# Moving the row-sum, reciprocal and normalise steps of an attention block one block later, beside the spreading of the maxima

A Trainium2 kernel in raw Bass, reviewed for correctness before it was run.

## The reference

~~~python
import numpy as np
import jax
import jax.numpy as jnp
def _softmax(x, axis=-1):
    return jax.nn.softmax(x, axis=axis)
def _gelu(x):
    return jax.nn.gelu(x, approximate=True)
def _silu(x):
    return jax.nn.silu(x)
def _sigmoid(x):
    return jax.nn.sigmoid(x)
def _layernorm(x, axis=-1, eps=1e-5):
    m = jnp.mean(x, axis=axis, keepdims=True)
    v = jnp.var(x, axis=axis, keepdims=True)
    return (x - m) / jnp.sqrt(v + eps)
def _scatter_add(tgt, idx, src, axis=0):
    return tgt.at[idx].add(src)
def _segment_sum(src, seg, n):
    return jax.ops.segment_sum(src, seg, n)
kernel_name = 'mk_conv_seq_d1_conv_nchw64_aabca4'
def setup_inputs(seed: int = 0):
    np.random.seed(seed)
    _w = jnp.asarray
    def _rec_inputs():
        import jax
        import jax.numpy as jnp
        _gk = jax.random.key(seed)
        x = -0.0009438 + 1 * jax.random.normal(jax.random.fold_in(_gk, 1), (2, 64, 96, 96), jnp.float32)
        return x
    x = _rec_inputs()
    def _L0_conv_setup():
        import jax, jax.numpy as jnp
        import numpy as np
        from jax import lax
        EPS = 1e-05
        def group_norm1(x, g, b):
            mu = jnp.mean(x, axis=(1, 2, 3), keepdims=True)
            var = jnp.var(x, axis=(1, 2, 3), keepdims=True)
            xn = (x - mu) * lax.rsqrt(var + EPS)
            return xn * g[None, :, None, None] + b[None, :, None, None]
        def dwconv(x, w, b):
            C = x.shape[1]
            k = w.shape[-1]
            p = k // 2
            out = lax.conv_general_dilated(x, w, (1, 1), [(p, p), (p, p)], dimension_numbers=('NCHW', 'OIHW', 'NCHW'), feature_group_count=C)
            return out + b[None, :, None, None]
        def conv1x1(x, w, b):
            return jnp.einsum('oc,bchw->bohw', w, x) + b[None, :, None, None]
        key = jax.random.key(seed)
        ks = jax.random.split(key, 10)
        B, C, H, W = (2, 64, 96, 96)
        s = 0.05
        return {'x': jax.random.normal(ks[0], (B, C, H, W), jnp.float32), 'n1_g': jnp.ones((C,), jnp.float32), 'n1_b': jnp.zeros((C,), jnp.float32), 'w3': jax.random.normal(ks[1], (C, 1, 3, 3), jnp.float32) * s, 'b3': jnp.zeros((C,), jnp.float32), 'w5': jax.random.normal(ks[2], (C, 1, 5, 5), jnp.float32) * s, 'b5': jnp.zeros((C,), jnp.float32), 'w7': jax.random.normal(ks[3], (C, 1, 7, 7), jnp.float32) * s, 'b7': jnp.zeros((C,), jnp.float32), 'gate_w': jax.random.normal(ks[4], (C, C), jnp.float32) * s, 'gate_b': jnp.zeros((C,), jnp.float32), 'proj_w': jax.random.normal(ks[5], (C, C), jnp.float32) * s, 'proj_b': jnp.zeros((C,), jnp.float32), 'n2_g': jnp.ones((C,), jnp.float32), 'n2_b': jnp.zeros((C,), jnp.float32), 'q_w': jax.random.normal(ks[6], (C, C), jnp.float32) * s, 'q_b': jnp.zeros((C,), jnp.float32), 'k_w': jax.random.normal(ks[7], (C, C), jnp.float32) * s, 'k_b': jnp.zeros((C,), jnp.float32), 'v_w': jax.random.normal(ks[8], (C, C), jnp.float32) * s, 'v_b': jnp.zeros((C,), jnp.float32)}
    _L0_conv_all = _L0_conv_setup()
    _L0_conv_in = {k: v for k, v in _L0_conv_all.items() if k in ('n1_g', 'n1_b', 'w3', 'b3', 'w5', 'b5', 'w7', 'b7', 'gate_w', 'gate_b', 'proj_w', 'proj_b', 'n2_g', 'n2_b', 'q_w', 'q_b', 'k_w', 'k_b', 'v_w', 'v_b', )}
    del _L0_conv_all
    return {
        "x": x,
        "L0_conv_n1_g": _L0_conv_in["n1_g"],
        "L0_conv_n1_b": _L0_conv_in["n1_b"],
        "L0_conv_w3": _L0_conv_in["w3"],
        "L0_conv_b3": _L0_conv_in["b3"],
        "L0_conv_w5": _L0_conv_in["w5"],
        "L0_conv_b5": _L0_conv_in["b5"],
        "L0_conv_w7": _L0_conv_in["w7"],
        "L0_conv_b7": _L0_conv_in["b7"],
        "L0_conv_gate_w": _L0_conv_in["gate_w"],
        "L0_conv_gate_b": _L0_conv_in["gate_b"],
        "L0_conv_proj_w": _L0_conv_in["proj_w"],
        "L0_conv_proj_b": _L0_conv_in["proj_b"],
        "L0_conv_n2_g": _L0_conv_in["n2_g"],
        "L0_conv_n2_b": _L0_conv_in["n2_b"],
        "L0_conv_q_w": _L0_conv_in["q_w"],
        "L0_conv_q_b": _L0_conv_in["q_b"],
        "L0_conv_k_w": _L0_conv_in["k_w"],
        "L0_conv_k_b": _L0_conv_in["k_b"],
        "L0_conv_v_w": _L0_conv_in["v_w"],
        "L0_conv_v_b": _L0_conv_in["v_b"],
    }
def reference(x, L0_conv_n1_g, L0_conv_n1_b, L0_conv_w3, L0_conv_b3, L0_conv_w5, L0_conv_b5, L0_conv_w7, L0_conv_b7, L0_conv_gate_w, L0_conv_gate_b, L0_conv_proj_w, L0_conv_proj_b, L0_conv_n2_g, L0_conv_n2_b, L0_conv_q_w, L0_conv_q_b, L0_conv_k_w, L0_conv_k_b, L0_conv_v_w, L0_conv_v_b):
    import jax
    import jax.numpy as jnp
    def _L0_conv_ref(x, n1_g, n1_b, w3, b3, w5, b5, w7, b7, gate_w, gate_b, proj_w, proj_b, n2_g, n2_b, q_w, q_b, k_w, k_b, v_w, v_b):
        import jax, jax.numpy as jnp
        import numpy as np
        from jax import lax
        EPS = 1e-05
        def group_norm1(x, g, b):
            mu = jnp.mean(x, axis=(1, 2, 3), keepdims=True)
            var = jnp.var(x, axis=(1, 2, 3), keepdims=True)
            xn = (x - mu) * lax.rsqrt(var + EPS)
            return xn * g[None, :, None, None] + b[None, :, None, None]
        def dwconv(x, w, b):
            C = x.shape[1]
            k = w.shape[-1]
            p = k // 2
            out = lax.conv_general_dilated(x, w, (1, 1), [(p, p), (p, p)], dimension_numbers=('NCHW', 'OIHW', 'NCHW'), feature_group_count=C)
            return out + b[None, :, None, None]
        def conv1x1(x, w, b):
            return jnp.einsum('oc,bchw->bohw', w, x) + b[None, :, None, None]
        B, C, H, W = x.shape
        h = group_norm1(x, n1_g, n1_b)
        f = dwconv(h, w3, b3) + dwconv(h, w5, b5) + dwconv(h, w7, b7)
        g = jax.nn.sigmoid(conv1x1(f, gate_w, gate_b))
        x = x + conv1x1(f * g, proj_w, proj_b)
        h = group_norm1(x, n2_g, n2_b)
        N = H * W
        q = conv1x1(h, q_w, q_b).reshape(B, C, N).transpose(0, 2, 1)
        k = conv1x1(h, k_w, k_b).reshape(B, C, N)
        v = conv1x1(h, v_w, v_b).reshape(B, C, N).transpose(0, 2, 1)
        scale = C ** (-0.5)
        attn = jax.nn.softmax(jnp.einsum('bnc,bcm->bnm', q, k) * scale, axis=-1)
        out = jnp.einsum('bnm,bmc->bnc', attn, v)
        out = out.transpose(0, 2, 1).reshape(B, C, H, W)
        return x + out
    def _gn(v, G=32, eps=1e-5):
        B_, C_, H_, W_ = v.shape
        g = v.reshape(B_, G, C_ // G, H_, W_)
        m = jnp.mean(g, axis=(2, 3, 4), keepdims=True)
        s = jnp.var(g, axis=(2, 3, 4), keepdims=True)
        return ((g - m) / jnp.sqrt(s + eps)).reshape(v.shape)
    def _ln_c(v, eps=1e-6):
        m = jnp.mean(v, axis=1, keepdims=True)
        s = jnp.var(v, axis=1, keepdims=True)
        return (v - m) / jnp.sqrt(s + eps)
    def _ln_t(v, eps=1e-5):
        m = jnp.mean(v, axis=-1, keepdims=True)
        s = jnp.var(v, axis=-1, keepdims=True)
        return (v - m) / jnp.sqrt(s + eps)
    def _to_tokens(v):
        B_, C_, H_, W_ = v.shape
        return v.reshape(B_, C_, H_ * W_).transpose(0, 2, 1)
    def _from_tokens(t, like):
        B_, C_, H_, W_ = like.shape
        return t.transpose(0, 2, 1).reshape(B_, C_, H_, W_)
    x = _L0_conv_ref(x, L0_conv_n1_g, L0_conv_n1_b, L0_conv_w3, L0_conv_b3, L0_conv_w5, L0_conv_b5, L0_conv_w7, L0_conv_b7, L0_conv_gate_w, L0_conv_gate_b, L0_conv_proj_w, L0_conv_proj_b, L0_conv_n2_g, L0_conv_n2_b, L0_conv_q_w, L0_conv_q_b, L0_conv_k_w, L0_conv_k_b, L0_conv_v_w, L0_conv_v_b)
    return x
_drawn_inputs = setup_inputs
def setup_inputs(seed=0):
    import zlib
    import numpy as np
    out = dict(_drawn_inputs(seed))
    spreads = {'L0_conv_n1_g': (1.0, 0.6),
     'L0_conv_n1_b': (0.0, 0.8),
     'L0_conv_b3': (0.0, 0.365),
     'L0_conv_b5': (0.0, 0.359),
     'L0_conv_b7': (0.0, 0.417),
     'L0_conv_gate_b': (0.0, 0.8),
     'L0_conv_proj_b': (0.0, 0.1),
     'L0_conv_n2_g': (1.0, 0.6),
     'L0_conv_n2_b': (0.0, 0.1),
     'L0_conv_q_b': (0.0, 0.8),
     'L0_conv_k_b': (0.0, 0.8),
     'L0_conv_v_b': (0.0, 0.1)}
    factors = {'L0_conv_gate_w': 6.101, 'L0_conv_q_w': 5.974, 'L0_conv_k_w': 5.855}
    for name, (base, spread) in spreads.items():
        noise = np.random.default_rng([zlib.crc32(name.encode()), seed]).standard_normal(out[name].shape)
        drawn = base * np.exp(spread * noise) if base else spread * noise
        out[name] = jnp.asarray(drawn.astype(out[name].dtype))
    for name, factor in factors.items():
        out[name] = (out[name] * factor).astype(out[name].dtype)
    return out
~~~

## The kernel before

This version passed the check below.

Parts that the change does not touch are left out, as marked.

~~~python
from contextlib import ExitStack
import numpy as np
import concourse.bass as bass
from concourse import mybir
F32 = mybir.dt.float32
F16 = mybir.dt.float16
ALU = mybir.AluOpType
ACT = mybir.ActivationFunctionType
AX = mybir.AxisListType
RMAX = bass.bass_isa.ReduceOp.max
B, C, H, W = 2, 64, 96, 96
P = 128
N = H * W
HR = H // 2
NHALF = HR * W
EPS = 1e-5
CH = 512
HCH = CH // 2
NCH = NHALF // CH
NBLK = N // CH
NPAIR = N // (2 * P)
NQT = CH // P
NVIS = NQT * NCH
GP = 4
NG = NPAIR // GP
NSLOT = 10
H_ACT, H_DVE = 2, 3
KW = 7
PAD = KW // 2
WINDOWS, GRP = 4, 32
WROWS = H // WINDOWS
WIN = WROWS + 2 * PAD
BIAS_ROW = WIN
XW = W + 2 * PAD
GROUPS, COLS = 4, 4
NK = C // GROUPS
NSET = NK // COLS
WN = WINDOWS * W
TAP_COLS = NK * KW
BAND_ROWS = 4
BAND_GROUPS = WROWS // BAND_ROWS
K_ROWS = KW + 1
AHEAD = 4
RESTART = 24
LASTS = NBLK - 1
NDUMP = NPAIR // 2
FOLD_AFTER = (2, 4, 6)
NFOLD = len(FOLD_AFTER)
NORMALIZE_AFTER = 15
CHAIN = 8
RECS = 8
QK_TOP = 2.0 ** 14
ROUNDING = 1.0 + 2.0 ** -10
ONE = 2.0 ** 14
M_ROW = 1.0 / (ONE * 64)
def program(nc, x, x_rows, conv_w, per_row, per_channel, matrices, matrices_t, out):
    with ExitStack() as ctx:
        def sb(name, shape, dt=F32):
            return ctx.enter_context(nc.sbuf_tensor(name, shape, dt))
        def sem(name):
            return ctx.enter_context(nc.semaphore(name))
        def flat(t):
            return t.rearrange("p a b -> p (a b)")
        f_dram = nc.dram_tensor("f_scratch", (B, C, N), F32, kind="Internal").ap()
        ident = sb("ident", [P, P])
        ident16 = sb("ident16", [P, P], F16)
        ones = sb("ones", [P, P])
        prm = sb("prm", [P, 7])
        G2, B2, GB, PB, VB, QB, KB = range(7)
# ... lines 70 to 74 left out
        WG, WP, WV, WQ, WK = range(5)
# ... lines 76 to 80 left out
        N_XR, N_BANDS = B * NK * WINDOWS * XW, TAP_COLS * WROWS
        N_E, N_Q = NSLOT * 2 * CH, NHALF
        N_SMALL = 4 * CH
        N_QK = N_E + N_SMALL
# ... lines 85 to 87 left out
        E = arena[:, 0:N_E].rearrange("p (t s c) -> p t s c", s=NSLOT, t=2)
# ... lines 89 to 91 left out
        QQ = arena[:, N_QK:N_QK + N_Q].bitcast(F16).rearrange("p (h n) -> p h n", h=2)
        KK = arena[:, N_QK + N_Q:N_QK + 2 * N_Q].bitcast(F16).rearrange("p (h n) -> p h n", h=2)
        x1 = arena[:, N_QK + 2 * N_Q:N_QK + 2 * N_Q + NHALF]
        N_QS = 2 * 3 * CH // 2
        arena2 = sb("arena2", [P, N_QS + 5 * CH])
        evac = arena2[:, 0:2 * GROUPS * WN].rearrange("p (s g n) -> p s g n", s=2, g=GROUPS)
        QS = arena2[:, 0:N_QS].bitcast(F16).rearrange("p (s k c) -> p s k c", s=2, k=3)
        accA = arena2[:, N_QS:N_QS + 4 * CH].rearrange("p (s c) -> p s c", s=2)
        accB = arena2[:, N_QS + 4 * CH:N_QS + 5 * CH]
        N_SHIFT, N_W = WROWS * GRP, GROUPS * TAP_COLS
# ... lines 102 to 119 left out
        QM = sb("QM", [P, 2, CH], F16)
        KD = sb("KD", [P, (NCH // 2 + 1) * 2 * P + NCH // 2 * CH], F16)
# ... lines 122 to 131 left out
        V = vals[:].rearrange("p (t h c) -> p t h c", h=2, c=C)
        T = E[:, 0, 0:4, :]
        TD = E[:, 0, 4:8, :]
        gs = E[:, 1, 0:4, :]
        QH, QL, KH, KL = QQ[:, 0, :], QQ[:, 1, :], KK[:, 0, :], KK[:, 1, :]
        ps = ctx.enter_context(nc.psum_tensor("ps", [P, 8, CH], F32))
        S_BANK, MX_BANK, ACC_BANK = 0, 4, 6
        SUM_BANK = MX_BANK
        GS_PAIRS = 4
        STAT_BANK = 3
        STAT1_BANK = (7, 3)
        PROJ_BANK = 2
# ... lines 144 to 212 left out
        rs_copied = sem("rs_copied")
        rec_ready = sem("rec_ready")
        folded = sem("folded")
        acc_copied = sem("acc_copied")
        pv_folded = sem("pv_folded")
        xst_biased = sem("xst_biased")
        twice_ready = sem("twice_ready")
# ... lines 220 to 222 left out
        QK_CHUNKS = [(0, 0)] + [(1, c) for c in range(NCH)] + [(0, c) for c in range(1, NCH)]
        ITEMS = QK_CHUNKS + [(2, g) for g in range(NCH)]
        LOOK = 3
        LATE = 2
        ITEM_BANK = (2, 3, 6)
        FIRST_MX = (0, 4)
        def looks_after(i):
            each = len(ITEMS) - LOOK - LATE
            return range(min(max(0, i - LOOK), each) * NVIS // each, min(max(0, i + 1 - LOOK), each) * NVIS // each)
        BESIDE = 2 * NSET - 2
        def conv_bank(s):
            return 4 if s >= BESIDE else 4 * (s % 2)
        def blk(b, j):
            return NBLK * b + j
        def slot_of(n, p):
            return (NPAIR * n + p) % NSLOT
        def by_difference(p):
            return p in (2, 3) or p >= GP and p % CHAIN not in (0, 3)
        def difference_cols(chunk):
            if chunk % 2:
                return slice(0, CH)
            return slice(2 * P, 4 * P) if chunk == 0 else slice(P, 3 * P)
        def kd_cols(chunk):
            first = chunk // 2 * (2 * P + CH) + chunk % 2 * 2 * P
            at = difference_cols(chunk)
            return slice(first, first + at.stop - at.start)
        def is_seeded(j, p):
            return p >= GP and not by_difference(p) and not (j and p == RESTART)
        def seeds_in(j, p):
            return sum(is_seeded(j, q) for q in range(p))
        def seeds_before(b, j, p):
            whole = b * (seeds_in(0, NPAIR) + (NBLK - 1) * seeds_in(1, NPAIR))
            if j:
                whole += seeds_in(0, NPAIR) + (j - 1) * seeds_in(1, NPAIR)
            return whole + seeds_in(j, p)
        def pair0(b, j):
            return NPAIR * blk(b, j)
        def dumped_block(b, j):
            return LASTS * b + j
        def dumps_before(b, j, g):
            return 16 * (NDUMP // 2 * dumped_block(b, j) + g // 2)
        def folds_before(d, i):
            return 16 * (NFOLD * d + i)
        block = ctx.enter_context(nc.Block())
        @block.sync
        def _(sp):
            def load_x(b):
                for h in (0, 1):
                    sp.dma_start(xs[C * h:C * h + C, :], x[b, :, h * NHALF:(h + 1) * NHALF]).then_inc(x_ready, 16)
            def load_x_chunk(b, c):
# ... lines 273 to 332 left out
            def pixels(at, half, h):
                return bass.ds(at + half * NHALF + h * HCH, HCH)
            def attend(b, i, par, store, queries=True, max_queries=True):
                n = blk(b, 2 * i + par)
                here, after, before = i * CH, (i + 1) * CH, (i - 1) * CH
# ... lines 338 to 353 left out
            def store_out(b, i, at, par):
                sp.wait_ge(o_ready, blk(b, 2 * i + par) + 2)
                for h in (0, 1):
                    sp.dma_start(out[b, :, pixels(at, par, h)], ot[C * h:C * h + C, par, :]
# ... lines 358 to 386 left out
            for par in (0, 1):
                sp.wait_ge(o_stored[par], 32 * (B * NBLK // 2 + 1))
        @block.gpsimd
        def _(pool):
            band = shifts[0:K_ROWS, :, :]
            nc.gpsimd.memset(band, 0.0).then_inc(pool_step, 1)
            nc.gpsimd.memset(ident[:], 0.0).then_inc(pool_step, 1)
            nc.gpsimd.memset(ones[:], 1.0).then_inc(const_ready, 1)
            nc.gpsimd.memset(flat(wT[:]), 0.0).then_inc(const_ready, 1)
            nc.gpsimd.memset(flat(wnat), 0.0).then_inc(const_ready, 1)
# ... lines 397 to 426 left out
            def first_a(n):
                a, z = slot_of(n, 0), slot_of(n, 2)
                pool.wait_ge(e_ready, NPAIR * n + 5)
                if n >= 2:
                    pool.wait_ge(rs_ready, n - 1)
                nc.gpsimd.tensor_tensor(accA[:, n % 2, :], E[:, 0, a:a + 2, :].rearrange("p s c -> p (s c)"),
                                        E[:, 0, z:z + 2, :].rearrange("p s c -> p (s c)"), ALU.add).then_inc(adda_free, 4)
            def dump(b, j, g):
# ... lines 435 to 441 left out
                else:
                    if d:
                        pool.wait_ge(dumped[k], dumps_before(b, j, g))
                    if d >= 2:
                        pool.wait_ge(folded, folds_before(d - 1, 0))
                    pool.dma_start(accD[:, d % 2, k, :], E[:, 1, at:at + 2, :].rearrange("p s c -> p (s c)")
                                   ).then_inc(dumped[k], 16)
            def fold_dumps(b, j, i):
                n, d = blk(b, j), dumped_block(b, j)
                if i == 0:
                    for k in (0, 1):
                        pool.wait_ge(dumped[k], dumps_before(b, j + 1, 0))
                    pool.dma_start(accD[:, d % 2, 0, :], accD[:, d % 2, 1, :], accum_op=ALU.add).then_inc(folded, 16)
                elif i == 1:
                    pool.wait_ge(folded, folds_before(d, 1))
                    pool.wait_ge(adda_free, NSLOT + NPAIR * (n + 1))
                    pool.dma_start(accA[:, n % 2, :], accD[:, d % 2, 0, :], accum_op=ALU.add).then_inc(folded, 16)
                else:
                    pool.wait_ge(folded, folds_before(d, 2))
                    pool.dma_start(accA[:, n % 2, 0:CH], accA[:, n % 2, CH:2 * CH], accum_op=ALU.add).then_inc(folded, 16)
            def fold_values(b, j):
                n = blk(b, j)
                pool.wait_ge(acc_copied, n + 1)
                pool.dma_start(pvc[:, 0, :, :], pvc[:, 1, :, :], accum_op=ALU.add).then_inc(pv_folded, 16)
            def total(b):
                n = blk(b, LASTS)
                pool.wait_ge(adda_free, NSLOT + NPAIR * (n + 1))
                pool.wait_ge(folded, folds_before(LASTS * (b + 1), 0))
                nc.gpsimd.tensor_tensor(accS[:], accA[:, n % 2, 0:CH], accA[:, n % 2, CH:2 * CH], ALU.add).then_inc(halves_added, 1)
                pool.wait_ge(halves_added, b + 1)
                pool.wait_ge(accb_out, b + 1)
                nc.gpsimd.tensor_tensor(accS[:], accS[:], accB[:], ALU.add).then_inc(sum_ready, 1)
            def finish(b, j):
                n = blk(b, j)
                pool.wait_ge(rec_ready, RECS * (n + 1))
                nc.gpsimd.tensor_tensor(pvt[:], pvs, rec[:], ALU.mult).then_inc(norm_done, 1)
                done = (b * (NBLK // 2) + j // 2) * 32
                pool.wait_ge(norm_done, n + 1)
                pool.wait_ge(xst_biased, dumped_block(b, j) + 1)
                pool.wait_ge(o_stored[j % 2], done + 32)
                nc.gpsimd.tensor_tensor(ot[:, j % 2, :], pvt[:], xst[:, j % 2, :], ALU.add).then_inc(o_ready, 1)
            def attend(b, j):
                n = blk(b, j)
                for g in range(NDUMP):
                    if g == 1:
                        first_a(n)
                    elif g:
                        add_a(n, g)
                    if j < LASTS:
                        dump(b, j, g)
                    if j and g in FOLD_AFTER:
                        fold_dumps(b, j - 1, FOLD_AFTER.index(g))
                    if j and g == 3:
                        fold_values(b, j - 1)
                    if j and g == NORMALIZE_AFTER:
                        finish(b, j - 1)
            for b in range(B):
                for c in range(NCH):
                    pool.wait_ge(sig_ready, NCH * b + c + 1)
                    at = f[:, c * CH:(c + 1) * CH]
                    nc.gpsimd.tensor_tensor(at, at, gs[:, c % 3, :], ALU.mult).then_inc(fg_ready, 1)
                pool.wait_ge(spread_ready, b + 1)
                nc.gpsimd.partition_all_reduce(reach[:], spread[:], P, RMAX).then_inc(reach_ready, 1)
                def low_of_queries(c, chunk):
                    n = 2 * NCH * b + c
                    cols = slice(chunk * CH, (chunk + 1) * CH)
                    pool.wait_ge(t_ready, n + 1)
                    pool.wait_ge(hi_ready, n + 1)
                    nc.gpsimd.tensor_tensor(QL[:, cols], T[:, c % 4, :], QH[:, cols], ALU.subtract).then_inc(lo_ready, 1)
                def keys_and_differences(c, chunk):
# ... lines 512 to 519 left out
                    if chunk % 2 == 0:
                        by_pair = "p (k i) -> p k i"
                        own = slice(0, 2) if chunk == 0 else slice(0, 4, 3)
                        cols = slice(chunk * CH, (chunk + 1) * CH)
                        nc.gpsimd.tensor_tensor(KL[:, cols].rearrange(by_pair, k=GP)[:, own, :],
                                                T[:, c % 4, :].rearrange(by_pair, k=GP)[:, own, :],
                                                KH[:, cols].rearrange(by_pair, k=GP)[:, own, :], ALU.subtract)
                def low_of_differences(c, chunk):
                    at = difference_cols(chunk)
# ... lines 529 to 531 left out
                for c, (which, chunk) in enumerate(QK_CHUNKS):
                    if which:
                        keys_and_differences(c, chunk)
                    if c and QK_CHUNKS[c - 1][0]:
                        low_of_differences(c - 1, QK_CHUNKS[c - 1][1])
                    if not which:
                        low_of_queries(c, chunk)
                for j in range(NBLK):
                    attend(b, j)
                if b + 1 < B:
                    total(b)
        @block.scalar
        def _(act):
            act.sem_inc(e_ready, 1)
            def exponentials(n, p):
# ... lines 547 to 551 left out
                if m >= NSLOT:
                    was, q = divmod(m - NSLOT, NPAIR)
                    b, j = divmod(was, NBLK)
                    if j < LASTS:
                        act.wait_ge(dumped[q // 2 % 2], dumps_before(b, j, q // 2) + 16)
                    else:
                        act.wait_ge(addb_free, NPAIR * b + q + 1)
                nc.scalar.activation(E[:, :, slot_of(n, p), :],
                                     ps[:, S_BANK + 2 * buf:S_BANK + 2 * buf + 2, :],
                                     ACT.Exp, scale=bnd[:, 6:7]).then_inc(e_ready, 1)
            def move_pv(n):
                act.wait_ge(pv_free, NSLOT + NPAIR * (n + 1))
                if n:
                    act.wait_ge(rs_ready, n)
                nc.scalar.activation(pvc.rearrange("p r h c -> p r (h c)"), ps[:, ACC_BANK:ACC_BANK + 2, :], ACT.Copy
                                     ).then_inc(acc_copied, 1)
            def add_bias(b, j):
                done = (b * (NBLK // 2) + j // 2) * 32
                act.wait_ge(xst_ready[j % 2], done + 32)
                nc.scalar.activation(xst[:, j % 2, :], xst[:, j % 2, :], ACT.Identity, bias=prm[:, VB:VB + 1]
                                     ).then_inc(xst_biased, 1)
            def copy_row_sums(n, bank):
                act.wait_ge(rs_ready, n + 1)
                if n:
                    act.wait_ge(rec_ready, RECS * n)
                    act.wait_ge(norm_done, n)
                nc.scalar.activation(flat(fin), ps[:, bank, :], ACT.Copy).then_inc(rs_copied, 1)
            def widen_maxima(n):
                act.wait_ge(m4_done, n + 1)
                if n:
                    act.wait_ge(mb_ready, n)
                nc.scalar.activation(negm[:], m4[:].unsqueeze(2).to_broadcast([P, NQT, C]), ACT.Copy, scale=-M_ROW
                                     ).then_inc(nm_ready, 1)
            def place_maxima(n):
                act.wait_ge(mb_ready, n + 1)
                nc.scalar.activation(QS[:, n % 2, 2, :].rearrange("p (q r i) -> p r q i", q=NQT, r=2),
                                     ps[:, S_BANK:S_BANK + 2, 0:NQT * C].rearrange("p r (q i) -> p r q i", q=NQT), ACT.Copy
                                     ).then_inc(m_ready, 1)
            def seed(b, j, p):
                n = blk(b, j)
                act.wait_ge(m_ready, n + 1)
                act.wait_ge(e_ready, NPAIR * n + p)
                at = S_BANK + 2 * (p % 2)
                nc.scalar.activation(ps[:, at:at + 2, :], QS[:, n % 2, 2, :].unsqueeze(1).to_broadcast([P, 2, CH]), ACT.Copy,
                                     scale=ONE * C).then_inc(seeded, 1)
            def attend(b, j):
                n = blk(b, j)
                for p in range(NPAIR):
                    if p == NPAIR - 1 and j + 1 < NBLK:
                        place_maxima(n + 1)
                    exponentials(n, p)
                    if p == RESTART - 1 and j:
                        copy_row_sums(n - 1, S_BANK)
                    if p == NPAIR - 3 and j + 1 < NBLK:
                        widen_maxima(n + 1)
                    if p + 2 < NPAIR and is_seeded(j, p + 2):
                        seed(b, j, p + 2)
                    if p == 1 and j:
                        move_pv(n - 1)
                    if p == RESTART + 2 and j:
                        add_bias(b, j - 1)
            def root(n):
                act.wait_ge(var_ready, n + 1)
                nc.scalar.activation(var[:, 1:2], var[:, 0:1], ACT.Sqrt).then_inc(root_ready, 1)
            def scale_rows(b, k):
                at = xr[:, b, k, :, PAD:PAD + W]
                nc.scalar.activation(at, at, ACT.Identity, bias=aff1[:, b, 1, k:k + 1], scale=aff1[:, b, 0, k:k + 1]
                                     ).then_inc(rows_scaled, 1)
            def take_bands(i):
                act.wait_ge(bands_ps, i + 1)
                nc.scalar.activation(bands[:, :, BAND_ROWS * i:BAND_ROWS * i + BAND_ROWS].rearrange("p m r -> p r m"),
                                     ps[:, i, 0:BAND_ROWS * TAP_COLS].rearrange("p (r m) -> p r m", r=BAND_ROWS), ACT.Copy
                                     ).then_inc(bands_out, 1)
            for i in range(BAND_GROUPS):
                take_bands(i)
# ... lines 627 to 631 left out
            for b in range(B):
# ... lines 633 to 635 left out
                for c in range(NCH):
# ... lines 637 to 642 left out
                    if b and c == 1:
                        move_pv(blk(b, 0) - 1)
                    if b and c == 6:
                        copy_row_sums(blk(b, 0) - 1, MX_BANK + 1)
                if b == 0:
                    act.wait_ge(conv_ps, BESIDE + 1)
                    act.wait_ge(f_out[BESIDE % 2], 16 * COLS * (BESIDE // 2))
                    nc.scalar.activation(evac[:, BESIDE % 2, :, :], ps[:, 4:8, 0:WN], ACT.Copy).then_inc(conv_out, 1)
                act.wait_ge(x1_spread, b + 1)
                nc.scalar.activation(spread[:, 1:2], spread[:, 1:2], ACT.Sqrt).then_inc(spread_ready, 1)
# ... lines 653 to 658 left out
                for i, (which, chunk) in enumerate(ITEMS):
# ... lines 660 to 662 left out
                    if which == 2:
                        act.wait_ge(v_ps, NCH * b + chunk + 1)
                        nc.scalar.activation(vals[:, chunk * CH:(chunk + 1) * CH], ps[:, bank, :], ACT.Copy).then_inc(v_out, 1)
                    else:
                        n = 2 * NCH * b + i
# ... lines 668 to 686 left out
        def _(dve):
# ... lines 688 to 694 left out
            def row_masks():
# ... lines 696 to 699 left out
                chain(nc.vector.tensor_scalar(edges[:, 0:2], edges[:, 0:2], -1.0, 1.0, ALU.mult, ALU.add))
                nc.vector.tensor_scalar(core[:], ones[:], edges[:, 2:3], None, ALU.mult).then_inc(core_ready, 1)
            def joint_kernel():
                dve.wait_ge(cw_in, 16)
# ... lines 704 to 790 left out
            def sums_out(b):
# ... lines 792 to 795 left out
                dve.wait_ge(accb_out, b + 1)
            def reciprocals(n, k):
                dve.wait_ge(rs_copied, n + 1)
                if n:
                    dve.wait_ge(norm_done, n)
                at = slice(k * HCH // RECS, (k + 1) * HCH // RECS)
                nc.vector.reciprocal(rec[:, at], rsum[:, at]).then_inc(rec_ready, 1)
            def normalize(n):
                dve.wait_ge(rec_ready, RECS * (n + 1))
                dve.wait_ge(o_ready, n + 1)
                nc.vector.tensor_tensor(pvt[:], pvs, rec[:], ALU.mult).then_inc(norm_done, 1)
            def write_out(b, j):
                n = blk(b, j)
                done = (b * (NBLK // 2) + j // 2) * 32
                dve.wait_ge(norm_done, n + 1)
                dve.wait_ge(xst_ready[j % 2], done + 32)
                dve.wait_ge(o_stored[j % 2], done + 32)
                nc.vector.scalar_tensor_tensor(out=ot[:, j % 2, :], in0=pvt[:], scalar=prm[:, VB:VB + 1],
                                               in1=xst[:, j % 2, :], op0=ALU.add, op1=ALU.add).then_inc(o_ready, 1)
            def attend(b, j):
                n = blk(b, j)
                for p in range(NPAIR):
                    if p < NPAIR - AHEAD:
                        if j + 1 < NBLK:
                            if j:
                                reduce_halves(NVIS * (n + 1) + AHEAD + p, AHEAD + p)
                            else:
                                v = p + p // 8
                                reduce_halves(NVIS * (n + 1) + v, v)
                    elif j + 2 < NBLK:
                        v = p - (NPAIR - AHEAD)
                        reduce_halves(NVIS * (n + 2) + v, v)
                    if j == LASTS and p + 1 < NPAIR:
                        add_b(b, n, p + 1)
                    if j == 0 and p < NPAIR - AHEAD and p % 8 == 7:
                        reduce_halves(NVIS * (n + 1) + p + p // 8 + 1, p + p // 8 + 1)
                    if p == NPAIR - AHEAD - 1 and j + 1 < NBLK:
                        maxima(n + 1)
                    if j:
                        if RESTART <= p < RESTART + RECS:
                            reciprocals(n - 1, p - RESTART)
                if j == LASTS:
                    sums_out(b)
            joint_kernel()
            dve.wait_ge(const_ready, 4)
            row_masks()
            nc.vector.tensor_tensor(twice[:], ident[:, 0:C], ident[:, C:P], ALU.add).then_inc(twice_ready, 1)
            row_stats(0)
            row_norm(0)
            for k in range(NSET):
                mask_rows(k)
            row_stats(1)
            take_convolved(0)
            row_norm(1)
            nc.vector.tensor_copy(ident16[:], ident[:]).then_inc(const_ready, 1)
            weight_norms()
            for s in range(1, BESIDE):
                take_convolved(s)
            for b in range(B):
# ... lines 855 to 858 left out
                for c in range(NCH):
# ... lines 860 to 863 left out
                    if b and c == NCH - 1:
                        dve.wait_ge(xst_ready[LASTS % 2], 32 * (NBLK // 2) * b)
                    at = x1[:, c * CH:(c + 1) * CH]
                    nc.vector.scalar_tensor_tensor(out=at, in0=ps[:, PROJ_BANK + c % 2, :], scalar=prm[:, PB:PB + 1],
# ... lines 868 to 883 left out
                norm(B + b, G2, B2)
                def normalize_x1(first, last):
                    at = slice(first * CH, last * CH)
                    nc.vector.tensor_scalar(f[:, at], x1[:, at], aff[:, 0:1], aff[:, 1:2], ALU.mult, ALU.add).then_inc(h_dve, 1)
# ... lines 888 to 912 left out
            n = blk(B - 1, NBLK - 1)
            dve.wait_ge(rs_ready, n + 1)
            dve.wait_ge(norm_done, n)
            nc.vector.reciprocal(rec[:], ps[:, MX_BANK + 1, 0:HCH]).then_inc(rec_ready, RECS)
            dve.wait_ge(rec_ready, RECS * (n + 1))
            dve.wait_ge(o_ready, n + 1)
            nc.vector.tensor_tensor(pvt[:], ps[:, MX_BANK + 1, HCH:CH], rec[:], ALU.mult).then_inc(norm_done, 1)
            write_out(B - 1, NBLK - 1)
        @block.tensor
        def _(pe):
            pe.sem_inc(pv_free, NSLOT)
            def stats(n, of, bank=STAT_BANK, between=None):
                pe.wait_ge(st_in, n + 1)
                nc.tensor.matmul(ps[:, bank, 0:2], of[:], mv[:], start=True, stop=True).then_inc(st_ps, 1)
                if between is not None:
                    between()
                pe.wait_ge(st_in, n + 2)
                nc.tensor.matmul(ps[:, bank, 2:3], of[:], dev[:, 1:2], start=True, stop=True).then_inc(st_ps, 1)
            def scores(b, j, p, peers):
                par = j % 2
# ... lines 933 to 963 left out
            def max_half(t, half, qt, kc, bank):
                rows = slice(C * t, C * t + C)
                for h in (0, 1):
                    a = nc.tensor.matmul(ps[C * h:C * h + C, bank + t, :], QM[rows, half, qt * P + C * h:qt * P + C * h + C],
                                         KH[rows, kc * CH:(kc + 1) * CH], start=True, stop=True)
                return a
            def max_scores(half, qt, kc, bank):
                max_half(0, half, qt, kc, bank)
# ... lines 972 to 976 left out
            def spread_maxima(n):
                pe.wait_ge(nm_ready, n + 1)
                for q in range(NQT):
                    for r in (0, 1):
                        rows = slice(C * r, C * r + C)
                        for h in (0, 1):
                            a = nc.tensor.matmul(ps[C * h:C * h + C, S_BANK + r, q * C:(q + 1) * C], negm[rows, q, :],
                                                 ident16[rows, rows], start=True, stop=True)
                a.then_inc(mb_ready, 1)
            def row_sums_of_parts(n, bank):
                pe.wait_ge(accb_out, B)
                for h in (0, 1):
                    nc.tensor.matmul(ps[C * h:C * h + C, bank, 0:HCH], ones[:, 0:C],
                                     accB[:, h * HCH:(h + 1) * HCH], start=True, stop=False)
                pe.wait_ge(adda_free, NSLOT + NPAIR * (n + 1))
                for k in (0, 1):
                    for h in (0, 1):
                        at = k * CH + h * HCH
                        nc.tensor.matmul(ps[C * h:C * h + C, bank, 0:HCH], ones[:, 0:C],
                                         accA[:, n % 2, at:at + HCH], start=False, stop=(k == 1))
                pe.wait_ge(acc_copied, n + 1)
                value_sums(bank, (0, 1))
            def value_sums(bank, parts):
                for r in parts:
                    for h in (0, 1):
                        a = nc.tensor.matmul(ps[C * h:C * h + C, bank, HCH:CH], twice[:], pvc[:, r, h, :],
                                             start=(r == 0), stop=(r == parts[-1]), skip_group_check=True)
                a.then_inc(rs_ready, 1)
            def row_sums(b, j, bank):
                n = blk(b, j)
                if j < LASTS:
                    pe.wait_ge(folded, folds_before(dumped_block(b, j) + 1, 0))
                    pe.wait_ge(pv_folded, 16 * (dumped_block(b, j) + 1))
                    sums, parts = accA[:, n % 2, :], (0,)
                else:
                    pe.wait_ge(sum_ready, b + 1)
                    pe.wait_ge(acc_copied, n + 1)
                    sums, parts = accS[:], (0, 1)
                for h in (0, 1):
                    nc.tensor.matmul(ps[C * h:C * h + C, bank, 0:HCH], ones[:, 0:C],
                                     sums[:, h * HCH:(h + 1) * HCH], start=True, stop=True)
                value_sums(bank, parts)
            def attend(b, i, par, first=False, looks=2):
                j = 2 * i + par
                n = blk(b, j)
                n0 = pair0(b, j)
                staged = (b * NCH + i + par + 1) * 64
                max_staged = (b * NCH + i + par + 1) * 32
                ahead_staged = (b * NCH + i + 2) * 32
                def visit(p, t):
                    if p < NPAIR - AHEAD:
                        if looks:
                            look(t, 1 - par, NVIS * (n + 1) + p + (p // 8 if first else AHEAD))
                    elif looks == 2:
                        look(t, par, NVIS * (n + 2) + p - (NPAIR - AHEAD))
                def following(p):
                    q = p + 2
                    if q < NPAIR:
                        if q == RESTART and not first:
                            pe.wait_ge(rs_copied, n)
                        scores(b, j, q, n0 + p + 1)
                    elif looks:
                        if q == NPAIR:
                            pe.wait_ge(m_ready, n + 2)
                            pe.wait_ge(qs_in[1 - par], staged)
                        scores(b, j + 1, q - NPAIR, n0 + p + 1)
                if looks:
                    pe.wait_ge(qm_in[1 - par], max_staged)
                for p in range(NPAIR):
                    if p == NPAIR - AHEAD and looks == 2:
                        pe.wait_ge(qm_in[par], ahead_staged)
                    if first or p > 1:
                        visit(p, 0)
                        following(p)
                        visit(p, 1)
                    elif p == 0:
                        visit(0, 0)
                        following(0)
                        visit(0, 1)
                        following(1)
                        visit(1, 0)
                    if p == RESTART - 3 and not first:
                        pe.wait_ge(e_ready, n0 + p + 3)
                        row_sums(b, j - 1, S_BANK)
                    if p == NPAIR - 3 and looks:
                        pe.wait_ge(e_ready, n0 + p + 3)
                        spread_maxima(n + 1)
                    if first and looks and p < NPAIR - AHEAD and p % 8 == 7:
                        for t in (0, 1):
                            look(t, 1 - par, NVIS * (n + 1) + p + p // 8 + 1)
                    if p == 0 and not first:
                        pe.wait_ge(acc_copied, n)
                    weigh(n, p)
                    if p == 0 and not first:
                        visit(1, 1)
            pe.wait_ge(shifts_ready, 1)
            pe.wait_ge(wsum_ready, 1)
            for i in range(BAND_GROUPS):
                for k in range(BAND_ROWS):
                    for g in range(GROUPS):
                        a = nc.tensor.matmul(ps[GRP * g:GRP * g + GRP, i, k * TAP_COLS:(k + 1) * TAP_COLS],
                                             shifts[0:K_ROWS, BAND_ROWS * i + k, :], wsum[0:K_ROWS, g * TAP_COLS:(g + 1) * TAP_COLS],
                                             start=True, stop=True, tile_position=(0, GRP * g))
                a.then_inc(bands_ps, 1)
            for bank in (BAND_GROUPS, BAND_GROUPS + 1):
                nc.tensor.matmul(ps[:, bank, 0:GROUPS * TAP_COLS], shifts[0:K_ROWS, 0:P // GRP, :].rearrange("p r i -> p (r i)"),
                                 wsum[0:K_ROWS, :], start=True, stop=True)
            pe.wait_ge(core_ready, 1)
            stats(0, core, STAT1_BANK[0])
            pe.wait_ge(bands_out, BAND_GROUPS)
            def convolve(b, q, taps=range(KW)):
# ... lines 1088 to 1092 left out
                for dx in taps:
                    for g in range(GROUPS):
                        rows = slice(GRP * g, GRP * g + GRP)
                        for h in range(COLS):
                            k = COLS * q + h
                            a = nc.tensor.matmul(
                                ps[GRP * h:GRP * h + WROWS, conv_bank(s) + g, 0:WN].rearrange("p (w x) -> p w x", x=W),
                                bands[rows, k * KW + dx, :], xr[rows, b, k, :, dx:dx + W],
# ... lines 1101 to 1116 left out
            for b in range(B):
                if b:
                    pe.wait_ge(e_ready, pair0(b, 0) + 1)
                def gate(c):
# ... lines 1121 to 1123 left out
                    nc.tensor.matmul(ps[:, c % 2, :], wT[:, WG, :], f[:, c * CH:(c + 1) * CH], start=True,
                                     stop=True).then_inc(gate_ready, 1)
                pe.wait_ge(f_in, 16 * 2 * NSET * (b + 1))
                gate(0)
                gate(1)
                for c in range(NCH):
# ... lines 1130 to 1137 left out
                    nc.tensor.matmul(ps[:, PROJ_BANK + c % 2, :], wT[:, WP, :], f[:, c * CH:(c + 1) * CH], start=True,
                                     stop=True).then_inc(proj_ready, 1)
                    if b == 0 and c < KW:
                        convolve(1, NSET - 2, (c,))
# ... lines 1142 to 1147 left out
                def block0_maxima(c):
# ... lines 1149 to 1153 left out
                    if c >= 2:
                        pe.wait_ge(mx_free, 2 * (NVIS * blk(b, 0) + c))
                    max_scores(0, qt, kc, FIRST_MX[c % 2])
                if b:
                    pe.wait_ge(rs_copied, NBLK * b)
                for i, (which, chunk) in enumerate(ITEMS):
                    if i == 2 and b == 0:
# ... lines 1161 to 1173 left out
                    else:
# ... lines 1175 to 1178 left out
                        nc.tensor.matmul(ps[:, bank, :], wT[:, WQ + which, :], f[:, chunk * CH:(chunk + 1) * CH], start=True,
                                         stop=True).then_inc(qk_ps, 1)
                    for c in looks_after(i):
                        block0_maxima(c)
                spread_maxima(blk(b, 0))
                pe.wait_ge(qs_in[0], 64 * (NCH * b + 1))
                pe.wait_ge(v_out, NCH * (b + 1))
                pe.wait_ge(m_ready, blk(b, 0) + 1)
                pe.wait_ge(lo_ready, 2 * NCH * (b + 1))
                scores(b, 0, 0, None)
# ... lines 1189 to 1197 left out
def kernel(**inputs):
# ... lines 1199 to 1203 left out
    columns = [np.tile(raw[n], 2)[:, None] for n in both]
# ... lines 1205 to 1230 left out
    for name, a in given.items():
        arrays[f"in_{name}"] = a = np.ascontiguousarray(a)
        args.append(nc.dram_tensor(f"in_{name}", a.shape, mybir.dt.from_np(a.dtype), kind="ExternalInput").ap())
    out = nc.dram_tensor("out", (B, C, N), F32, kind="ExternalOutput").ap()
# ... lines 1235 to 1238 left out
~~~

## The change

The softmax denominators and value sums of a query block were formed in the middle of the next block. There they interrupted the score pipeline and forced pair `RESTART` to run without a seed. For every block but the last two of a batch, the new `late_sums` forms them at the end of the next block, in the unused upper columns of the two score banks that already hold the spread maxima. ScalarE copies them with `copy_late_sums` before the banks return to scores. The reciprocals, bias and final GpSimd step then run early in the block after that, while the last block keeps the old mid-block path for its predecessor.

~~~diff
--- before.py
+++ after.py
@@ -46,8 +46,10 @@
 NDUMP = NPAIR // 2
 FOLD_AFTER = (2, 4, 6)
 NFOLD = len(FOLD_AFTER)
 NORMALIZE_AFTER = 15
+LATE_RECIPROCALS = 2
+LATE_NORMALIZE_AFTER = 5
 CHAIN = 8
 RECS = 8
 QK_TOP = 2.0 ** 14
 ROUNDING = 1.0 + 2.0 ** -10
@@ -246,16 +248,13 @@
             first = chunk // 2 * (2 * P + CH) + chunk % 2 * 2 * P
             at = difference_cols(chunk)
             return slice(first, first + at.stop - at.start)
         def is_seeded(j, p):
-            return p >= GP and not by_difference(p) and not (j and p == RESTART)
+            return p >= GP and not by_difference(p) and not (j == LASTS and p == RESTART)
         def seeds_in(j, p):
             return sum(is_seeded(j, q) for q in range(p))
         def seeds_before(b, j, p):
-            whole = b * (seeds_in(0, NPAIR) + (NBLK - 1) * seeds_in(1, NPAIR))
-            if j:
-                whole += seeds_in(0, NPAIR) + (j - 1) * seeds_in(1, NPAIR)
-            return whole + seeds_in(j, p)
+            return (LASTS * b + j) * seeds_in(0, NPAIR) + b * seeds_in(LASTS, NPAIR) + seeds_in(j, p)
         def pair0(b, j):
             return NPAIR * blk(b, j)
         def dumped_block(b, j):
             return LASTS * b + j
@@ -492,9 +491,11 @@
                     if j and g in FOLD_AFTER:
                         fold_dumps(b, j - 1, FOLD_AFTER.index(g))
                     if j and g == 3:
                         fold_values(b, j - 1)
-                    if j and g == NORMALIZE_AFTER:
+                    if j >= 2 and g == LATE_NORMALIZE_AFTER:
+                        finish(b, j - 2)
+                    if j == LASTS and g == NORMALIZE_AFTER:
                         finish(b, j - 1)
             for b in range(B):
                 for c in range(NCH):
                     pool.wait_ge(sig_ready, NCH * b + c + 1)
@@ -569,8 +570,14 @@
                 done = (b * (NBLK // 2) + j // 2) * 32
                 act.wait_ge(xst_ready[j % 2], done + 32)
                 nc.scalar.activation(xst[:, j % 2, :], xst[:, j % 2, :], ACT.Identity, bias=prm[:, VB:VB + 1]
                                      ).then_inc(xst_biased, 1)
+            def copy_late_sums(n):
+                act.wait_ge(rs_ready, n + 1)
+                if n:
+                    act.wait_ge(rec_ready, RECS * n)
+                    act.wait_ge(norm_done, n)
+                nc.scalar.activation(fin, ps[:, S_BANK:S_BANK + 2, HCH:CH], ACT.Copy).then_inc(rs_copied, 1)
             def copy_row_sums(n, bank):
                 act.wait_ge(rs_ready, n + 1)
                 if n:
                     act.wait_ge(rec_ready, RECS * n)
@@ -598,18 +605,22 @@
                 n = blk(b, j)
                 for p in range(NPAIR):
                     if p == NPAIR - 1 and j + 1 < NBLK:
                         place_maxima(n + 1)
+                        if j:
+                            copy_late_sums(n - 1)
                     exponentials(n, p)
-                    if p == RESTART - 1 and j:
+                    if p == RESTART - 1 and j == LASTS:
                         copy_row_sums(n - 1, S_BANK)
                     if p == NPAIR - 3 and j + 1 < NBLK:
                         widen_maxima(n + 1)
                     if p + 2 < NPAIR and is_seeded(j, p + 2):
                         seed(b, j, p + 2)
                     if p == 1 and j:
                         move_pv(n - 1)
-                    if p == RESTART + 2 and j:
+                    if p == LATE_RECIPROCALS + 2 and j >= 2:
+                        add_bias(b, j - 2)
+                    if p == RESTART + 2 and j == LASTS:
                         add_bias(b, j - 1)
             def root(n):
                 act.wait_ge(var_ready, n + 1)
                 nc.scalar.activation(var[:, 1:2], var[:, 0:1], ACT.Sqrt).then_inc(root_ready, 1)
@@ -830,11 +841,12 @@
                     if j == 0 and p < NPAIR - AHEAD and p % 8 == 7:
                         reduce_halves(NVIS * (n + 1) + p + p // 8 + 1, p + p // 8 + 1)
                     if p == NPAIR - AHEAD - 1 and j + 1 < NBLK:
                         maxima(n + 1)
-                    if j:
-                        if RESTART <= p < RESTART + RECS:
-                            reciprocals(n - 1, p - RESTART)
+                    if j >= 2 and LATE_RECIPROCALS <= p < LATE_RECIPROCALS + RECS:
+                        reciprocals(n - 2, p - LATE_RECIPROCALS)
+                    if j == LASTS and RESTART <= p < RESTART + RECS:
+                        reciprocals(n - 1, p - RESTART)
                 if j == LASTS:
                     sums_out(b)
             joint_kernel()
             dve.wait_ge(const_ready, 4)
@@ -1001,8 +1013,16 @@
                     for h in (0, 1):
                         a = nc.tensor.matmul(ps[C * h:C * h + C, bank, HCH:CH], twice[:], pvc[:, r, h, :],
                                              start=(r == 0), stop=(r == parts[-1]), skip_group_check=True)
                 a.then_inc(rs_ready, 1)
+            def late_sums(b, j):
+                n = blk(b, j)
+                pe.wait_ge(folded, folds_before(dumped_block(b, j) + 1, 0))
+                for h in (0, 1):
+                    nc.tensor.matmul(ps[C * h:C * h + C, S_BANK, HCH:CH], ones[:, 0:C],
+                                     accA[:, n % 2, h * HCH:(h + 1) * HCH], start=True, stop=True)
+                pe.wait_ge(pv_folded, 16 * (dumped_block(b, j) + 1))
+                value_sums(S_BANK + 1, (0,))
             def row_sums(b, j, bank):
                 n = blk(b, j)
                 if j < LASTS:
                     pe.wait_ge(folded, folds_before(dumped_block(b, j) + 1, 0))
@@ -1031,14 +1051,16 @@
                         look(t, par, NVIS * (n + 2) + p - (NPAIR - AHEAD))
                 def following(p):
                     q = p + 2
                     if q < NPAIR:
-                        if q == RESTART and not first:
+                        if q == RESTART and j == LASTS:
                             pe.wait_ge(rs_copied, n)
                         scores(b, j, q, n0 + p + 1)
                     elif looks:
                         if q == NPAIR:
                             pe.wait_ge(m_ready, n + 2)
+                            if j:
+                                pe.wait_ge(rs_copied, n)
                             pe.wait_ge(qs_in[1 - par], staged)
                         scores(b, j + 1, q - NPAIR, n0 + p + 1)
                 if looks:
                     pe.wait_ge(qm_in[1 - par], max_staged)
@@ -1054,14 +1076,16 @@
                         following(0)
                         visit(0, 1)
                         following(1)
                         visit(1, 0)
-                    if p == RESTART - 3 and not first:
+                    if p == RESTART - 3 and j == LASTS:
                         pe.wait_ge(e_ready, n0 + p + 3)
                         row_sums(b, j - 1, S_BANK)
                     if p == NPAIR - 3 and looks:
                         pe.wait_ge(e_ready, n0 + p + 3)
                         spread_maxima(n + 1)
+                        if j:
+                            late_sums(b, j - 1)
                     if first and looks and p < NPAIR - AHEAD and p % 8 == 7:
                         for t in (0, 1):
                             look(t, 1 - par, NVIS * (n + 1) + p + p // 8 + 1)
                     if p == 0 and not first:
~~~

## The check

The check is the build for the chip, then a run in the instruction-level simulator with its race detector on. The run must end, and the outputs must be finite and agree with the reference within bounds. The ways it can end:

A. it passes
B. a data race: two accesses to the same memory (SBUF, PSUM or DRAM) that nothing orders, a PSUM bank conflict among them
C. a semaphore race: a wait that different increments can meet, or an increment or clear that is not ordered with a wait and can change what the wait sees
D. deadlock or hang: instructions wait on each other for ever, whether the build finds the cycle, the simulator stops, or the run times out
E. NaN or inf turns up in an output or on the way
F. wrong values: finite, but they differ from the reference by more than the check allows
G. a read of memory that was never written or still holds another tile's data, or an access out of bounds
H. the build refuses the kernel: no space, an operand or instruction that the hardware rules do not allow, or a check of the builder such as low-precision accumulation
I. the chip stops the program with an error

## The review, before the run

Sizes: `NBLK`=18, `LASTS`=17, `NPAIR`=36, `RECS`=8. Pair p scores into banks 0–1 when even and 2–3 when odd.

**Banks 0 and 1 at the block's end (least trusted).** At p=33 PE waits `e_ready >= n0+36`. The initial increment makes that mean pair 34's exponentials are done, so the banks are free. `spread_maxima(n + 1)` then writes columns 0:256 of both banks, and its last matmul increments `mb_ready`. PE goes straight on to `late_sums(b, j - 1)`, which writes columns 256:512 of bank 0 and then of bank 1.

ScalarE at p=35 runs `place_maxima(n + 1)`, which waits only for `mb_ready` and reads `ps[:, S_BANK:S_BANK + 2, 0:NQT * C]`, the same two banks on all 128 partitions. Nothing makes `late_sums` wait for that read, because its waits are `folded` and `pv_folded`. Both are normally met long before, by GpSimd's work at g=2..6 of the same block. The `m_ready`, n+2 wait comes only in `following(34)`, after `late_sums`. `rs_ready` orders the second copy, not the first.

ScalarE is typically already parked on `mb_ready`. Its read of 512 elements per partition therefore starts just as PE begins two fp32 matmuls of 256 columns into bank 0. The columns are disjoint, so no value is overwritten. The Trainium skill's PSUM page says a TensorE write and a ScalarE read in one bank and quadrant collide even at disjoint columns. This first occurs at b=0, j=1 and repeats through j=16. The shown code of the earlier version has no such overlap: `row_sums` used bank 0 alone, and ScalarE read it only after `rs_ready`.

**Return of the banks to scores.** `following(34)` waits for `m_ready` n+2 and `rs_copied` n. `copy_late_sums(n-1)` brings `rs_copied` to n. Safe.

**Written bits.** The `start=True` matmuls clear bits but leave the maxima's data. Pair 0 of the next block is unseeded and covers the banks again. Pair 24 may be seeded when j<17, since nothing disturbs bank 0 in mid-block any more.

**Seed counts.** One batch holds 17 blocks of type 0 and one of type `LASTS`. `(LASTS*b + j)*s0 + b*sL` plus the part within the block matches.

**`fin`, `rec`, `norm_done`.** `copy_late_sums(m)` waits `rec_ready >= 8m` and `norm_done >= m`. Block m-1 is finished at g=5 of the block in which block m is copied. In block 17, block 15 finishes at g=5, before the p=23 copy of block 16. The layout also holds: bank 0 goes to the sums half of `fin` and bank 1 to the values half, as in the flat copy.

**`accA`, `pvc`.** `first_a(n)` waits `rs_ready >= n-1` and `move_pv(n)` waits `rs_ready >= n`. Away from the batch edges both are met by `late_sums` in the preceding block. Fold order is unchanged.

**`xst_biased`.** Blocks 0..15 come from j=2..17 and block 16 from the `LASTS` branch. That is 17 per batch and agrees with `dumped_block`.

**Deadlock.** VectorE's reciprocals at p=2..9 wait for a copy made at p=35 of the previous block. GpSimd blocks at g=5 only after adding and dumping pairs up to about 11, so ten slots let ScalarE run well past p=9. SP is the unseen part. `store_out` now waits until g=5 of a later block. If it stood before that block's query loads, PE would wait on `qs_in` for ever. With loads first, the usual order, it is safe.

**Numerics.** The operands and arithmetic of the row-sum, reciprocal and normalise steps are unchanged.

Chances: A 22, B 59, C 3, D 10, E 1, F 2, G 1, H 1, I 1.
Forecast: B

## The result

The version failed with a data race.

~~~text
PsumBankConflict: PSUM bank conflict (core 0): Activation READ(ps) and the earlier PE WRITE(ps) both use PSUM bank 0, partitions 0-31, and nothing orders them: the earlier instruction is PE instruction #2717 and engine Activation is only synchronized with PE instructions through #2716. Two engines may not access one 2048-byte PSUM bank within the same 32-partition quadrant at the same time, reads included and whether or not their bytes overlap (here partitions 0-63 on PE and 0-127 on Activation): the bank is one single-ported RAM per partition and the hardware does not arbitrate. On trn2 the NEFF runs to completion and NRT reports TRAINIUM_NC_ERROR_TYPE_PSUM_COLLISION (NRT_EXEC_COMPLETED_WITH_ERR, code 1004), a colliding read can return corrupted data and a colliding Activation or DVE write is mostly dropped; measured for every pairing of a PE write, an Activation read or write and a DVE read or write in one block, clean across quadrants and across banks. Order the two with a semaphore wait, or put them on different banks. (neuron-cc's scheduler fences such pairs, in a pass concourse does not run; Tile serializes the accesses to each PSUM bank.)
Prior Instruction I-23037 :  PE Matmult wait:S[folded]>=48 out=[dt.float32@ps_set+256:[[4096, 64], [1, 256]]] in=[dt.float32@arena2_set+1536:[[4096, 128], [1, 256]], dt.float32@ones_set:[[128, 128], [1, 64]]] start_tensor_calc=True stop_tensor_calc=True tile_size=(128, 64) tile_position=(0, 0) 
Current Instruction I-5739 : ACT Activation wait:S[mb_ready]>=3 out=[dt.float16@arena2_set+1024:[[8192, 128], [64, 2], [128, 4], [1, 64]]] in=[dt.float32@ps_set:[[4096, 128], [512, 2], [1, 256]], 0, 1, 0] func=ActivationFunctionType.Copy  update:S[m_ready]++1
~~~

## The repair

A later version passed the same check. Against the failing version:

~~~diff
--- before.py
+++ after.py
@@ -598,23 +598,25 @@
                 n = blk(b, j)
                 act.wait_ge(m_ready, n + 1)
                 act.wait_ge(e_ready, NPAIR * n + p)
                 at = S_BANK + 2 * (p % 2)
                 nc.scalar.activation(ps[:, at:at + 2, :], QS[:, n % 2, 2, :].unsqueeze(1).to_broadcast([P, 2, CH]), ACT.Copy,
                                      scale=ONE * C).then_inc(seeded, 1)
             def attend(b, j):
                 n = blk(b, j)
                 for p in range(NPAIR):
-                    if p == NPAIR - 1 and j + 1 < NBLK:
+                    if p == NPAIR - 1 and j == 0:
                         place_maxima(n + 1)
-                        if j:
-                            copy_late_sums(n - 1)
                     exponentials(n, p)
+                    if p == NPAIR - 1 and 0 < j < LASTS:
+                        act.wait_ge(rs_ready, n)
+                        place_maxima(n + 1)
+                        copy_late_sums(n - 1)
                     if p == RESTART - 1 and j == LASTS:
                         copy_row_sums(n - 1, S_BANK)
                     if p == NPAIR - 3 and j + 1 < NBLK:
                         widen_maxima(n + 1)
                     if p + 2 < NPAIR and is_seeded(j, p + 2):
                         seed(b, j, p + 2)
                     if p == 1 and j:
                         move_pv(n - 1)
                     if p == LATE_RECIPROCALS + 2 and j >= 2:
~~~

## Why

**The fault.** The change puts a new PE write directly behind an old one in the same two banks. At `p == NPAIR - 3`, PE runs `spread_maxima(n + 1)`, which writes columns 0:256 of banks 0 and 1. Its last matmul carries `a.then_inc(mb_ready, 1)`. The new lines

`if j:`
`late_sums(b, j - 1)`

follow at once and write `ps[C * h:C * h + C, S_BANK, HCH:CH]`, then bank 1 through `value_sums(S_BANK + 1, (0,))`.

ScalarE's `place_maxima(n + 1)` reads `ps[:, S_BANK:S_BANK + 2, 0:NQT * C]`. That is both banks on all 128 partitions. Its only wait is `act.wait_ge(mb_ready, n + 1)`, which covers PE up to the end of `spread_maxima`. The waits in `late_sums` are `folded` and `pv_folded`, which DMAs issued from GpSimd raise, so they do not hold PE back for ScalarE's read. PE's wait on `m_ready` stands in `following(34)`, after `late_sums`. So neither access waits for the other.

**The message, counted out.**
- `wait:S[folded]>=48`: `folds_before(d + 1, 0)` is 48·(d+1), so d=0 and the call is `late_sums(0, 0)`, made at b=0, j=1.
- The output `ps_set+256` on 64 partitions is bank 0, h=0. The input `arena2_set+1536` is `accA[:, 0, ...]`, since `N_QS` is 1536. This is the first matmul of `late_sums`.
- `wait:S[mb_ready]>=3` is `place_maxima(2)`, that is n+1 with n=1. Increments 1, 2 and 3 come from the spreads for blocks 0, 1 and 2.

ScalarE is ordered through PE #2716 and the conflict is with #2717. That fits the last matmul of `spread_maxima` followed by the first of `late_sums`. The columns are disjoint. The conflict is over the bank and quadrant, not over bytes.

The earlier version passed. Its code shows nothing that writes these banks between `spread_maxima` and the `m_ready` wait.

**The repair.** The line that cures it is `act.wait_ge(rs_ready, n)` in front of `place_maxima(n + 1)` for `0 < j < LASTS`. `rs_ready` rises once per block, and its n-th increment is on the last matmul of `late_sums` for block n-1. The Trainium skill's TensorE page says matmuls complete in program order, so that increment covers the writes to bank 0 as well as bank 1. The read now follows all of them. PE does not return to these banks before `m_ready` n+2 and `rs_copied` n. The order is real, so this is a cure and not a silenced check.

The guard `j == 0` keeps the old place where no `late_sums` runs. The two conditions together cover the same blocks as `j + 1 < NBLK`. `copy_late_sums` still runs directly after `place_maxima` and already waited on `rs_ready`.

Moving the two calls behind `exponentials(n, p)` adds no order against `late_sums` in the code shown: PE issues the scores of pair 35 in `following(33)`, before `spread_maxima`, and `late_sums` does not touch that pair's banks 2 and 3. It lets ScalarE work on that pair while PE forms the sums.

**Not settled.** No run shows the new wait with `place_maxima` left in front of `exponentials`. In the code shown, `late_sums` does not need pair 35, so that form looks free of a cycle (not run). How the two accesses fall in time is not shown either.

## On a chip

It can do harm on a chip: the Trainium skill's PSUM page reports that a TensorE write against a ScalarE read in one bank and quadrant at the same time raises `PSUM_COLLISION` (status 1004) even at disjoint columns, and that the colliding reader mostly gets wrong data, which here would be the maxima copied into `QS`. Whether the two overlap in time on a given run is not shown, but the code has PE going on without a ScalarE wait and ScalarE released by the matmul just before.

## The review in hindsight

The review was right in letter, place and first trip. The deciding step was to ask what `place_maxima` waits for and what `late_sums` waits for, as two separate questions: "Nothing makes `late_sums` wait for that read, because its waits are `folded` and `pv_folded`." It then noted that `m_ready` is waited for only afterwards, and that disjoint columns do not help within one bank. It named b=0, j=1, which the counts `folded>=48` and `mb_ready>=3` confirm.

Its remark that ScalarE "is typically already parked on `mb_ready`" is a statement about timing that no run above shows. The argument does not depend on it, since the missing order alone is enough.

The hang it left open over `store_out` is closed by the repaired version. That version passed without a change to the store path.

## What to carry to other kernels

When new matmuls are packed into the free columns of a PSUM bank that already holds a result, list every engine that still reads or writes the bank and check that each such access is ordered against the new writes too. A semaphore raised by the earlier matmul says nothing about matmuls issued behind it. Count PSUM ownership by bank and 32-partition quadrant, not by column. Making the reader wait for the increment on the last of the new matmuls puts it behind all of them; check as well that PE's next write to those banks waits for the read.
